# A change to a kernel

A Trainium2 kernel in raw Bass. Each change is traced through the code before it is run; then its result is given, and at the end why.

## The inputs

From the reference program:

~~~python
kernel_name = 'mk_vit_tower_d2_tok_img768_r4_58d432'
~~~

The reference program's inputs, by name, type and shape:

~~~text
x: float32 [64, 3, 224, 224]
L0_tok_W: float32 [192, 768]
L0_tok_b: float32 [192]
L0_attn_ln_w: float32 [192]
L0_attn_w_comp: float32 [192, 128]
L0_attn_w_qkv: float32 [128, 576]
L0_attn_w_reso: float32 [128, 48]
L0_attn_qn_w: float32 [16]
L0_attn_kn_w: float32 [16]
L0_attn_w_outgate: float32 [128, 192]
L0_attn_head_decay: float32 [12]
L0_attn_temperature: float32 [1]
L0_attn_w_proj: float32 [192, 192]
L0_attn_memn_w: float32 [192]
L0_attn_ffn_ln_w: float32 [192]
L0_attn_w1: float32 [192, 512]
L0_attn_w2: float32 [192, 512]
L0_attn_w3: float32 [512, 192]
L0_ffn_ln1_g: float32 [192]
L0_ffn_ln1_b: float32 [192]
L0_ffn_W1: float32 [768, 192]
L0_ffn_b1: float32 [768]
L0_ffn_ln2_g: float32 [768]
L0_ffn_ln2_b: float32 [768]
L0_ffn_W2: float32 [192, 768]
L0_ffn_b2: float32 [192]
L0_ffn_sparsity: float32 []
L1_attn_Wq: float32 [192, 192]
L1_attn_bq: float32 [192]
L1_attn_Wk: float32 [192, 192]
L1_attn_bk: float32 [192]
L1_attn_Wv: float32 [192, 192]
L1_attn_bv: float32 [192]
L1_attn_Wout: float32 [192, 192]
L1_attn_bout: float32 [192]
L1_ffn_w1: float32 [768, 192]
L1_ffn_b1: float32 [768]
L1_ffn_alpha_w1: float32 [768]
L1_ffn_alpha_a1: float32 [192]
L1_ffn_w2: float32 [192, 768]
L1_ffn_b2: float32 [192]
L1_ffn_alpha_w2: float32 [192]
L1_ffn_alpha_a2: float32 [768]
~~~

## The kernel

This version passes the check below. Parts that the changes do not touch are left out, as marked.

~~~python
from contextlib import ExitStack
import numpy as np
import concourse.bass as bass
from concourse import mybir
F32 = mybir.dt.float32
BF16 = mybir.dt.bfloat16
I32 = mybir.dt.int32
ALU = mybir.AluOpType
ACT = mybir.ActivationFunctionType
X = mybir.AxisListType.X
IMAGES, CHANNELS, SIDE, GRID = 64, 3, 224, 14
PATCH = SIDE // GRID
TOKENS = GRID * GRID
D = 192
KT = 2
KP = D // KT
PIX = CHANNELS * PATCH * PATCH
PIX_T = PIX // 128
H, DH = 12, 16
CH = TOKENS // 2
LAT = 128
GH = 512
GJ = GH // 128
HID = 768
HJ = HID // 128
HG = H // 4
EPS_LN, EPS_RMS = 1e-5, 1e-6
ROUND = 1.5 * 2.0 ** 23
QN, QP = -8.0, 7.0
N_W = D * HID
TILES = IMAGES * TOKENS // 128
GROUP, GROUP_C, GROUP_P = 448, 4, 112
GROUPS = IMAGES * TOKENS // GROUP
def reuse(eng, done, n, bufs=2):
    if isinstance(n, int) and n <= bufs:
        return
    eng.wait_ge(done, n - bufs)
def landed(n, buf, dmas=1):
    return (n + (1 - buf)) * (8 * dmas)
class Steps:
    def __init__(self, sem):
        self.sem, self.count = sem, 0
    def begin(self, eng):
        eng.sem_clear(self.sem)
        self.count = 0
    def mark(self, ins):
        self.count += 1
        ins.then_inc(self.sem, 1)
    def wait(self, eng):
        eng.wait_ge(self.sem, self.count)
    def link(self, eng, ins):
        self.mark(ins)
        self.wait(eng)
def pipeline(eng, items, stages, body):
    first = stages + 1
    end = items - (items - first) % 2
    def peeled(step):
        body(*[(step - k + 1, (step - k) % 2) if 0 <= step - k < items else None for k in range(stages)])
    for step in range(first):
        peeled(step)
    with eng.Fori(first, end - 1, 2) as it:
        for u in range(2):
            body(*[(eng.snap(it + (u - k + 1)), (first + u - k) % 2) for k in range(stages)])
    for step in range(end, items + stages - 1):
        peeled(step)
def build(nc, t, out, phases=4):
    ctx = ExitStack()
    def sem(name):
        return nc.alloc_semaphore(name)
    def psum(name):
        return ctx.enter_context(nc.psum_tensor(name, [128, 512], F32))
    with ctx:
        bank = [psum(f"bank{i}") for i in range(8)]
        scratch = [nc.dram_tensor(f"residual_{i}", (IMAGES, TOKENS, D), F32, kind="Internal").ap()
# ... lines 75 to 89 left out
COS = [1.0, -1 / 2, 1 / 24, -1 / 720, 1 / 40320, -1 / 3628800, 1 / 479001600, -1 / 87178291200]
PHASES = 4
class Quantile:
    def __init__(self, nc, ctx, sem):
        def sb(name, shape, dt=F32):
            return ctx.enter_context(nc.sbuf_tensor(name, shape, dt))
# ... lines 96 to 107 left out
def phase_a(nc, t, dst, bank, sem, stored, quant):
    with ExitStack() as ctx:
        def sb(name, shape, dt=F32):
            return ctx.enter_context(nc.sbuf_tensor("a_" + name, shape, dt))
        def s(name):
            return sem("a_" + name)
        C = 2
        ident = sb("ident", [128, 128])
        w_tok = sb("w_tok", [128, PIX_T, D])
        b_tok = sb("b_tok", [CH, D])
# ... lines 118 to 187 left out
        def two_chunks(b):
            return b[:CH, 0:2 * D].rearrange("p (c d) -> p c d", c=C)
# ... lines 190 to 193 left out
        out_p = bank[1][:CH, 0:C * H * (DH + 1)]
        xt_p = bank[1][:KP, 0:KT * TOKENS].rearrange("p (k n) -> p k n", k=KT)
        qkr_p, vg_p = [bank[2], bank[4]], [bank[3], bank[5]]
        qt_p, kt_p = [bank[2], bank[4]], [bank[3], bank[5]]
# ... lines 198 to 205 left out
        xn_ready = s("xn_ready")
        xt_done = s("xn_transposed")
        xt_copied = s("xn_t_ready")
        lat_done = s("latent_projected")
        lat_tanhed = s("latent_tanh")
# ... lines 211 to 249 left out
        down_done = s("down_done")
        hn_ready = s("h_new_ready")
        amp_ready = s("gate_amplitude")
        base_tanhed = s("base_gate_tanh")
# ... lines 254 to 259 left out
        loads = [
            (ident[:], t["ident"]), (w_tok[:], t["w_tok"]), (b_tok[:], t["tok_b"].partition_broadcast(CH)),
            (w_comp[:], t["w_comp"]), (w_lat[:], t["w_lat"]), (w_proj[:], t["w_proj"]),
            (w_gu[:], t["w_gu"]), (w_down[:], t["w_down"]),
# ... lines 264 to 277 left out
        def _(sp):
            with nc.allow_non_contiguous_dma(reason="small vectors by row"):
                for to, of in loads:
                    sp.dma_start(to, of).then_inc(constants, 16)
            def body(s0, s1, s2, s3, s4):
                if s0:
                    n, p = s0
                    reuse(sp, tok_done, n)
                    sp.dma_start(pixels[:, p], t["pixels"][n - 1]).then_inc(pixels_in[p], 16)
                if s4:
                    n, p = s4
                    sp.wait_ge(hn_ready, n)
                    sp.dma_start(dst[n - 1].rearrange("(c p) d -> p c d", c=C), h_new[:, p]).then_inc(stored[p], 16)
            pipeline(sp, IMAGES, 5, body)
            for p in range(2):
                sp.wait_ge(stored[p], 8 * IMAGES)
        @block.tensor
        def _(pe):
            def transpose4(to, of):
                for c in range(C):
                    for k in range(KT):
                        last = pe.transpose(to[:, k, c * CH:(c + 1) * CH], of[:, c, k * KP:(k + 1) * KP],
                                            ident[:CH, :CH])
                return last
            def gate_up(n, j):
                for part in range(2):
                    for k in range(KT):
                        last = pe.matmul(gu_p[j % 2][:, part * TOKENS:(part + 1) * TOKENS],
                                         w_gu[:, k, part, j * 128:(j + 1) * 128], xf_t[:, k, :],
                                         start=(k == 0), stop=(k == KT - 1))
                last.then_inc(gu_done, 1)
            def all_scores(n, p, c):
                for j in range(4):
                    if c:
                        pe.wait_ge(st_masked, (n - 1) * 8 + j + 1)
                    for g in range(HG):
                        r = slice(32 * j, 32 * j + 32)
                        last = pe.matmul(bank[4 + j][:CH, g * CH:(g + 1) * CH],
                                         qk_t[r, p, c, 1, g, :], qk_t[r, p, c, 0, g, :], start=True, stop=True)
                    last.then_inc(st_done, 1)
            def project(c):
                pe.matmul(qkr_p[c][:CH, 0:432], lat[:, c * CH:(c + 1) * CH], w_lat[:, 0:432], start=True, stop=True)
                pe.matmul(vg_p[c][:CH, 0:384], lat[:, c * CH:(c + 1) * CH], w_lat[:, 432:816],
                          start=True, stop=True).then_inc(proj_done, 1)
            def attend(n, p, c):
                for hd in range(H):
                    g, j = hd // 4, hd % 4
                    pe.matmul(out_p[:, (c * H + hd) * 17:(c * H + hd + 1) * 17], scores[:, c, j * HG + g, :],
                              v_f[:, p, c, hd, :], start=(c == 0 and hd == 0), stop=(c == 0),
                              skip_group_check=True)
            def body(s0, s1, s2, s3):
# ... lines 329 to 341 left out
                if s1:
                    n, p = s1
                    pe.wait_ge(xt_copied, n)
                    for k in range(KT):
                        last = pe.matmul(lat_p, w_comp[:, k, :], xn_t[:, k, :], start=(k == 0), stop=(k == KT - 1))
                    last.then_inc(lat_done, 1)
                if s2:
                    pe.wait_ge(qkt_copied, s2[0] * 4)
                    reuse(pe, hn_ready, s2[0], 2)
                    all_scores(*s2, 0)
                if s1:
# ... lines 353 to 372 left out
                if s3:
                    n, p = s3
                    reuse(pe, hn_ready, n, 1)
                    if s2:
                        pe.wait_ge(st_masked, s2[0] * 8)
# ... lines 378 to 390 left out
                if s2:
                    n, p = s2
                    pe.wait_ge(o_ready, n)
                    transpose4(xt_p, o).then_inc(ot_done, 1)
                if s3:
                    n, p = s3
# ... lines 397 to 412 left out
                if s0:
                    n, p = s0
                    pe.wait_ge(xn_ready, n * 2)
                    transpose4(xt_p, xn).then_inc(xt_done, 1)
                if s1:
                    n, p = s1
                    pe.wait_ge(act_read, n * 2)
                    pe.wait_ge(gate_ready, n * 2)
                    for c in range(C):
                        pe.wait_ge(qkf_ready, (n - 1) * 2 + c + 1)
                        for part, to in enumerate((qt_p[c], kt_p[c])):
                            for g in range(HG):
                                last = pe.transpose(to[:, g * CH:(g + 1) * CH],
                                                    qk_f[:, p, c, part * H + 4 * g:part * H + 4 * g + 4, :]
                                                    .rearrange("p a b -> p (a b)"), ident[:CH, :CH])
                            last.then_inc(qkt_done, 1)
                if s3:
# ... lines 430 to 441 left out
                if s2:
                    n, p = s2
                    pe.wait_ge(xf_ready, n)
                    if s0:
                        pe.wait_ge(xt_copied, s0[0])
                    transpose4(xt_p, xf).then_inc(xft_done, 1)
            pe.wait_ge(prepped, 2)
            pipeline(pe, IMAGES, 4, body)
        @block.scalar
        def _(act):
# ... lines 452 to 463 left out
            def tanh_up(n, j):
                act.wait_ge(gu_done, (n - 1) * GJ + j + 1)
                nc.scalar.activation(up_tanh[:, j, :], gu_p[j % 2][:, 0:TOKENS], ACT.Tanh, scale=0.5)\
                    .then_inc(gu_tanhed, 1)
            def body(s0, s1, s2, s3):
# ... lines 469 to 491 left out
                if s2:
                    act.wait_ge(ot_done, s2[0])
                    nc.scalar.copy(o_t[:], xt_p).then_inc(ot_copied, 1)
                if s3:
                    tanh_up(s3[0], 2)
# ... lines 497 to 509 left out
                if s0:
                    n, p = s0
                    act.wait_ge(xt_done, n)
                    nc.scalar.copy(xn_t[:], xt_p).then_inc(xt_copied, 1)
                if s2:
                    n, p = s2
# ... lines 516 to 530 left out
                if s2:
                    act.wait_ge(xft_done, s2[0])
                    nc.scalar.copy(xf_t[:], xt_p).then_inc(xft_copied, 1)
            pipeline(act, IMAGES, 4, body)
        @block.gpsimd
        def _(pool):
            ts, tt = nc.gpsimd.tensor_scalar, nc.gpsimd.tensor_tensor
            def body(s0, s1, s2, s3):
# ... lines 539 to 559 left out
                G = [gate[:, i, :] for i in range(10)]
# ... lines 561 to 572 left out
                def cos_part(n, c):
                    pool.wait_ge(qkn_ready, (n - 1) * 2 + c + 1)
                    for part in range(2):
                        hs = slice(part * H, part * H + H)
                        last = tt(qk_c[:, c, hs, :], qk_n[:, c, hs, :],
                                  rope_cos[:, c, part].unsqueeze(1).broadcast_to([CH, H, DH]), ALU.mult)
                    last.then_inc(qkc_ready, 1)
# ... lines 580 to 591 left out
                if s2:
# ... lines 593 to 595 left out
                    tt(x_r[:], x_r[:], power[:CH, 0:C], ALU.pow).then_inc(xr_ready, 1)
                    reuse(pool, hn_ready, n)
                    tt(h_x1[:, p], h_x0[:, p], attn[:], ALU.add).then_inc(hx_ready, 1)
                if s1:
# ... lines 600 to 626 left out
        def _(dve):
            ts, tt, stt = nc.vector.tensor_scalar, nc.vector.tensor_tensor, nc.vector.scalar_tensor_tensor
            done = [0]
            def prep(ins):
                done[0] += 1
                ins.then_inc(prep_v, 1)
                dve.wait_ge(prep_v, done[0])
# ... lines 634 to 674 left out
            def square_sums(n, c):
                dve.wait_ge(sq_ready, (n - 1) * 2 + c + 1)
                last = nc.vector.tensor_reduce(qk_ms[:, c, :], qk_sq[:, c, :].rearrange("p (n e) -> p n e", e=DH),
                                               X, ALU.add)
                return last
            def gated_ffn(n, j):
                dve.wait_ge(gu_tanhed, (n - 1) * GJ + j + 1)
                stt(up_silu[:, j, :], up_tanh[:, j, :], 1.0, gu_p[j % 2][:, 0:TOKENS], ALU.add, ALU.mult)\
                    .then_inc(silu_ready, 1)
                dve.wait_ge(silu_ready, (n - 1) * GJ + j + 1)
                tt(gated[:, j, :], up_silu[:, j, :], gu_p[j % 2][:, TOKENS:2 * TOKENS], ALU.mult)\
                    .then_inc(gated_ready, 1)
            def norm_x(n, p, c):
                dve.wait_ge(ln_scaled, n)
                ts(xn[:, c, :], h[:, p, c, :], mv[:, p, c, 0:1], r_both[:, p, c:c + 1],
                   ALU.subtract, ALU.mult).then_inc(xn_ready, 1)
            def body(s0, s1, s2, s3):
# ... lines 692 to 806 left out
                if s3:
# ... lines 808 to 816 left out
                    if not (isinstance(n, int) and n <= 2):
                        dve.wait_ge(stored[p], landed(n - 2, p))
                    tt(h_new[:, p], down_p, h_x1[:, p], ALU.add).then_inc(hn_ready, 1)
            pipeline(dve, IMAGES, 4, body)
def phase_b(nc, t, src, dst, bank, sem, arrived, stored, quant):
    with ExitStack() as ctx:
        def sb(name, shape, dt=F32):
            return ctx.enter_context(nc.sbuf_tensor("b_" + name, shape, dt))
        def s(name):
            return sem("b_" + name)
        HALF = HID // 2
        ident = sb("ident", [128, 128])
        w1 = sb("w1", [KP, KT, HID])
        w2 = sb("w2", [128, HJ, D])
# ... lines 831 to 891 left out
        down_done = s("down_done")
        hn_ready = s("h_new_ready")
        steps_p = Steps(s("ln1_steps_on_gpsimd"))
        steps_p2 = Steps(s("ln2_steps_on_gpsimd"))
        src_t = src.rearrange("i n d -> (i n) d").rearrange("(t p) d -> t p d", p=128)
        dst_t = dst.rearrange("i n d -> (i n) d").rearrange("(t p) d -> t p d", p=128)
        loads = [
            (ident[:], t["ident"]), (w1[:], t["f_w1"]), (w2[:], t["f_w2"]),
            (gb1[:, 0, :], t["ln1_g"].rearrange("(k p) -> p k", p=KP)),
            (gb1[:, 1, :], t["ln1_b"].rearrange("(k p) -> p k", p=KP)),
# ... lines 902 to 908 left out
        def _(sp):
            with nc.allow_non_contiguous_dma(reason="small vectors by row"):
                for to, of in loads:
                    sp.dma_start(to, of).then_inc(constants, 16)
            for p in range(2):
                sp.wait_ge(arrived[p], 8 * IMAGES)
            def body(s0, s1, s2, s3):
                if s0:
                    n, p = s0
                    reuse(sp, y_ready, n)
                    reuse(sp, hb_ready, n)
                    sp.dma_start(h_in[:, p], src_t[n - 1]).then_inc(h_loaded[p], 16)
                if s3:
                    n, p = s3
                    sp.wait_ge(hn_ready, n)
                    sp.dma_start(dst_t[n - 1], h_new[:, p]).then_inc(stored[p], 16)
            pipeline(sp, TILES, 4, body)
            for p in range(2):
                sp.wait_ge(stored[p], 8 * TILES)
        @block.tensor
        def _(pe):
            pe.wait_ge(counts_done, 1)
            pe.matmul(bank[0][:, 0:4], quant.ones[:], per[:], start=True, stop=True).then_inc(summed, 1)
            pe.wait_ge(rows_ready, 1)
            for half in range(2):
                for k in range(KT):
                    pe.matmul(up_p[half], beta1[:, k, :], w1[:, k, half * HALF:(half + 1) * HALF],
                              start=(k == 0), stop=(k == KT - 1))
            for j in range(HJ):
                last = pe.matmul(down_p, beta2[:, j, :], w2[:, j, :], start=(j == 0), stop=(j == HJ - 1))
            last.then_inc(beta_done, 1)
            pe.wait_ge(prepped, 1)
            def up(n, p, half):
                if not (isinstance(n, int) and n == 1):
                    pe.wait_ge(z_ready, (n - 1) * 2)
                for k in range(KT):
                    last = pe.matmul(up_p[half], y_t[:, p, k, :], w1[:, k, half * HALF:(half + 1) * HALF],
                                     start=(k == 0), stop=(k == KT - 1))
                last.then_inc(up_done, 1)
            def body(s0, s1, s2):
                if s1:
                    pe.wait_ge(yt_copied, s1[0])
                    up(*s1, 0)
                if s2:
                    n, p = s2
                    pe.wait_ge(gn_ready, n)
                    for half in range(2):
                        for j in range(3):
                            at = (half * 3 + j) * 128
                            last = pe.transpose(gt_p[half][:, j * 128:(j + 1) * 128], gn[:, p, at:at + 128], ident[:])
                        last.then_inc(gt_done, 1)
                if s1:
                    up(*s1, 1)
                if s2:
                    n, p = s2
                    pe.wait_ge(gta_copied, n)
                    pe.wait_ge(gtb_copied, n)
                    reuse(pe, hn_ready, n, 1)
                    for j in range(HJ):
                        last = pe.matmul(down_p, g_t[:, j, :], w2[:, j, :], start=(j == 0), stop=(j == HJ - 1))
                    last.then_inc(down_done, 1)
                if s0:
                    n, p = s0
                    pe.wait_ge(y_ready, n)
                    reuse(pe, yt_copied, n, 1)
                    for k in range(KT):
                        last = pe.transpose(yt_p[:, k, :], y[:, p, k * KP:(k + 1) * KP], ident[:])
                    last.then_inc(yt_done, 1)
            pipeline(pe, TILES, 3, body)
        @block.scalar
        def _(act):
            def gelus(n, p, half):
                act.wait_ge(z_ready, (n - 1) * 2 + half + 1)
                hs = slice(half * HALF, (half + 1) * HALF)
                nc.scalar.activation(gelu[:, p, hs], z[:, hs], ACT.Gelu_apprx_tanh).then_inc(gelu_ready, 1)
            def body(s0, s1, s2):
                if s1:
                    n, p = s1
                    reuse(act, gn_ready, n)
                    gelus(n, p, 0)
                if s2:
                    n, p = s2
                    act.wait_ge(gt_done, (n - 1) * 2 + 1)
                    reuse(act, down_done, n, 1)
                    nc.scalar.copy(g_t[:, 0:3, :].rearrange("p j n -> p (j n)"), gt_p[0]).then_inc(gta_copied, 1)
                if s1:
                    gelus(*s1, 1)
                if s0:
                    n, p = s0
                    act.wait_ge(yt_done, n)
                    if not (isinstance(n, int) and n <= 2):
                        act.wait_ge(up_done, (n - 2) * 2)
                    nc.scalar.copy(y_t[:, p], yt_p).then_inc(yt_copied, 1)
            pipeline(act, TILES, 3, body)
        @block.gpsimd
        def _(pool):
            tt = nc.gpsimd.tensor_tensor
            nc.gpsimd.memset(power[:], -0.5)
            nc.gpsimd.memset(eps[:], EPS_LN)
            pool.wait_ge(least_done, 1)
            nc.gpsimd.partition_all_reduce(least[:, 2:4], least[:, 0:2], 128, bass.bass_isa.ReduceOp.max)\
                .then_inc(least_all, 1)
            pool.wait_ge(prepped, 1)
            def body(s0, s1, s2):
                if s0:
                    n, p = s0
                    steps_p.begin(pool)
                    pool.wait_ge(mv_ready, n)
                    link = lambda ins: steps_p.link(pool, ins)
                    var, R = mv[:, p, 1:2], [r[:, p, i:i + 1] for i in range(4)]
                    link(tt(R[0], var, eps[:], ALU.add))
                    link(tt(R[0], R[0], power[:], ALU.pow))
                    link(tt(R[1], R[0], R[0], ALU.mult))
                    link(tt(R[1], R[1], var, ALU.mult))
                    link(tt(R[1], R[1], eps[:], ALU.add))
                    link(tt(R[2], R[1], power[:], ALU.pow))
                    tt(R[3], R[2], R[0], ALU.mult).then_inc(r_ready, 1)
                if s1:
                    n, p = s1
                    reuse(pool, hn_ready, n)
                    pool.wait_ge(h_loaded[p], landed(n, p))
                    tt(h_b2[:, p], h_in[:, p], b2[:], ALU.add).then_inc(hb_ready, 1)
                    steps_p2.begin(pool)
                    pool.wait_ge(mv2_ready, n)
                    steps_p2.link(pool, tt(r2[:, p], mv2[:, p, 1:2], eps[:], ALU.add))
                    tt(r2[:, p], r2[:, p], power[:], ALU.pow).then_inc(r2_ready, 1)
            pipeline(pool, TILES, 3, body)
        @block.vector
        def _(dve):
            ts, tt, stt = nc.vector.tensor_scalar, nc.vector.tensor_tensor, nc.vector.scalar_tensor_tensor
            prep_v.begin(dve)
            def prep(ins):
                prep_v.link(dve, ins)
# ... lines 1042 to 1087 left out
            def bias(n, half):
                hs = slice(half * HALF, (half + 1) * HALF)
                dve.wait_ge(up_done, (n - 1) * 2 + half + 1)
                tt(z[:, hs], up_p[half], b1[:, hs], ALU.add).then_inc(z_ready, 1)
            def body(s0, s1, s2):
# ... lines 1093 to 1118 left out
                if s2:
# ... lines 1120 to 1122 left out
                    if not (isinstance(n, int) and n <= 2):
                        dve.wait_ge(stored[p], landed(n - 2, p))
                    tt(h_new[:, p], down_p, h_b2[:, p], ALU.add).then_inc(hn_ready, 1)
                if s1:
                    n, p = s1
# ... lines 1128 to 1130 left out
def phase_c(nc, t, src, dst, bank, sem, arrived, stored):
    with ExitStack() as ctx:
        def sb(name, shape, dt=F32):
            return ctx.enter_context(nc.sbuf_tensor("c_" + name, shape, dt))
        def s(name):
            return sem("c_" + name)
        S = IMAGES
        B = 2
        PAIRS = H // 2
        ident = sb("ident", [128, 128])
        w_q = sb("w_q", [KP, KT, HG, 128])
        w_k = sb("w_k", [KP, KT, HG, 128])
# ... lines 1143 to 1204 left out
        hb_ready = s("h_plus_bias")
        hn_ready = s("h_new_ready")
        loads = [
            (ident[:], t["ident"]), (w_q[:], t["w_q"]), (w_k[:], t["w_k"]), (w_v[:], t["w_v"]),
            (w_out[:], t["w_out"]), (b_qk[:, 0, :], t["b_q"]), (b_qk[:, 1, :], t["b_k"]),
            (b_out[:], t["b_out"].partition_broadcast(128)),
        ] + [(b_v[64 * o:64 * o + 64, b, :], t["b_v"][o].partition_broadcast(64)) for o in range(2) for b in range(B)]
        block = ctx.enter_context(nc.Block())
        def rows_of(dram, n, b):
            return dram.rearrange("i (t b) d -> t b i d", b=B)[n - 1, b]
        @block.sync
        def _(sp):
            with nc.allow_non_contiguous_dma(reason="small vectors by row"):
                for to, of in loads:
                    sp.dma_start(to, of).then_inc(constants, 16)
            for p in range(2):
                sp.wait_ge(arrived[p], 8 * TILES)
            def body(s0, s1, s2, s3, s4):
                if s0:
                    n, p = s0
                    reuse(sp, y_ready, n)
                    for b in range(B):
                        sp.dma_start(h_in[64 * b:64 * b + 64, p], rows_of(src, n, b)).then_inc(h_loaded[p], 16)
                if s2:
                    n, p = s2
                    reuse(sp, hb_ready, n)
                    for b in range(B):
                        sp.dma_start(h_res[64 * b:64 * b + 64, p], rows_of(src, n, b)).then_inc(res_loaded[p], 16)
                if s4:
                    n, p = s4
                    sp.wait_ge(hn_ready, n)
                    for b in range(B):
                        sp.dma_start(rows_of(dst, n, b), h_new[64 * b:64 * b + 64, p]).then_inc(stored[p], 16)
            pipeline(sp, TILES, 5, body)
            for p in range(2):
                sp.wait_ge(stored[p], 16 * TILES)
        @block.tensor
        def _(pe):
# ... lines 1243 to 1245 left out
            def project_qk(n, p, w, to, done):
                for g in range(HG):
                    for k in range(KT):
                        last = pe.matmul(to[:, g * 128:(g + 1) * 128], w[:, k, g, :], y_t[:, p, k, :],
                                         start=(k == 0), stop=(k == KT - 1))
                last.then_inc(done, 1)
            def body(s0, s1, s2, s3):
                if s1:
# ... lines 1254 to 1258 left out
                    for k in range(KT):
                        last = pe.transpose(yt_p[:, k, :], y[:, k * KP:(k + 1) * KP], ident[:])
                    last.then_inc(yt_done, 1)
                if s2:
# ... lines 1263 to 1274 left out
                if s3:
                    n, p = s3
                    pe.wait_ge(p_ready, n)
                    for half in range(2):
                        for j in range(3):
                            pair = half * 3 + j
                            last = pe.transpose(pt_p[half][:, j * 128:(j + 1) * 128],
                                                probs[:, p, 2 * pair:2 * pair + 2, :].rearrange("p a b -> p (a b)"),
                                                ident[:])
                        last.then_inc(pt_done, 1)
                if s1:
                    n, p = s1
                    pe.wait_ge(yt_copied, n)
                    reuse(pe, v_ready, n, 1)
                    reuse(pe, hn_ready, n, 3)
                    for o in range(2):
                        for b in range(B):
# ... lines 1292 to 1308 left out
                if s3:
                    n, p = s3
                    pe.wait_ge(a_ready, n)
                    for k in range(KT):
                        last = pe.transpose(yt_p[:, k, :], a[:, k * KP:(k + 1) * KP], ident[:])
                    last.then_inc(at_done, 1)
                if s1:
# ... lines 1316 to 1326 left out
        def _(act):
            def body(s0, s1, s2, s3):
                if s1:
                    n, p = s1
                    act.wait_ge(yt_done, n)
                    reuse(act, k_done, n)
                    nc.scalar.copy(y_t[:, p], yt_p).then_inc(yt_copied, 1)
                if s3:
                    n, p = s3
                    for half in range(2):
                        act.wait_ge(pt_done, (n - 1) * 2 + half + 1)
                        nc.scalar.copy(p_t[:, 3 * half:3 * half + 3, :].rearrange("p j n -> p (j n)"), pt_p[half])\
                            .then_inc(pt_copied, 1)
                if s2:
                    n, p = s2
                    act.wait_ge(diff_ready, n)
                    if not (isinstance(n, int) and n <= 2):
                        act.wait_ge(pt_done, (n - 2) * 2)
                    nc.scalar.activation(probs[:, p], diff[:], ACT.Exp).then_inc(p_ready, 1)
                if s1:
                    n, p = s1
                    act.wait_ge(q_done, n)
                    if not (isinstance(n, int) and n <= 2):
                        act.wait_ge(s_done, (n - 2) * 4)
                    for g in range(HG):
                        last = nc.scalar.activation(q_t[:, p, g, :], q_p[:, g * 128:(g + 1) * 128], ACT.Identity,
                                                    bias=b_qk[:, 0, g:g + 1], scale=DH ** -0.5)
                    last.then_inc(q_ready, 1)
                if s3:
                    n, p = s3
                    act.wait_ge(at_done, n)
                    nc.scalar.copy(a_t[:], yt_p).then_inc(at_copied, 1)
            act.wait_ge(prepped, 1)
            pipeline(act, TILES, 4, body)
        @block.gpsimd
        def _(pool):
            tt = nc.gpsimd.tensor_tensor
            nc.gpsimd.memset(power[:], -0.5)
            nc.gpsimd.memset(eps[:], EPS_LN)
            nc.gpsimd.memset(v[:], 0.0).then_inc(v_preset, 1)
            pool.wait_ge(v_preset, 1)
            for o in range(2):
                last = nc.gpsimd.memset(v[64 * o:64 * o + 64, :, :, :, o, DH:DH + 1], 1.0)
            last.then_inc(v_preset, 1)
            pool.wait_ge(constants, 16 * len(loads))
            def body(s0, s1, s2, s3):
                if s0:
                    n, p = s0
                    steps_p.begin(pool)
                    pool.wait_ge(mv_ready, n)
                    steps_p.link(pool, tt(r[:, p:p + 1], mv[:, p, 1:2], eps[:], ALU.add))
                    tt(r[:, p:p + 1], r[:, p:p + 1], power[:], ALU.pow).then_inc(r_ready, 1)
                if s3:
                    n, p = s3
                    pool.wait_ge(res_loaded[p], landed(n, p, B))
                    reuse(pool, hn_ready, n, 1)
                    tt(h_b[:], h_res[:, p], b_out[:], ALU.add).then_inc(hb_ready, 1)
            pipeline(pool, TILES, 4, body)
        @block.vector
        def _(dve):
            ts, tt = nc.vector.tensor_scalar, nc.vector.tensor_tensor
            dve.wait_ge(constants, 16 * len(loads))
            dve.wait_ge(v_preset, 2)
            ts(b_qk[:, 0, :], b_qk[:, 0, :], DH ** -0.5, None, ALU.mult).then_inc(prepped, 1)
            def body(s0, s1, s2, s3):
                if s0:
                    n, p = s0
                    front_v.begin(dve)
                    dve.wait_ge(h_loaded[p], landed(n, p, B))
                    front_v.link(dve, nc.vector.bn_stats(stats[:], h_in[:, p]))
                    nc.vector.bn_aggr(mv[:, p, :], stats[:]).then_inc(mv_ready, 1)
                if s2:
                    n, p = s2
                    for j in range(4):
                        dve.wait_ge(s_done, (n - 1) * 4 + j + 1)
                        last = nc.vector.tensor_reduce(top[:, 3 * j:3 * j + 3],
                                                       bank[4 + j][:, 0:HG * S].rearrange("p (g n) -> p g n", g=HG),
                                                       X, ALU.max)
                    last.then_inc(top_ready, 1)
                    dve.wait_ge(top_ready, n)
                    reuse(dve, p_ready, n, 1)
                    for j in range(4):
                        last = tt(diff[:, 3 * j:3 * j + 3, :],
                                  bank[4 + j][:, 0:HG * S].rearrange("p (g n) -> p g n", g=HG),
                                  top[:, 3 * j:3 * j + 3].unsqueeze(2).broadcast_to([128, HG, S]), ALU.subtract)
                    last.then_inc(diff_ready, 1)
                if s1:
                    n, p = s1
                    dve.wait_ge(v_done, n)
                    reuse(dve, pv_done, n)
                    for o in range(2):
                        rws = slice(64 * o, 64 * o + 64)
                        last = tt(v[rws, p, :, :, o, 0:DH].rearrange("p b r e -> p (b r) e"),
                                  v_p[rws, :].rearrange("p (r e) -> p r e", e=DH),
                                  b_v[rws].rearrange("p b (r e) -> p (b r) e", e=DH), ALU.add)
                    last.then_inc(v_ready, 1)
                if s0:
                    n, p = s0
                    dve.wait_ge(r_ready, n)
                    reuse(dve, yt_done, n, 1)
                    ts(y[:], h_in[:, p], mv[:, p, 0:1], r[:, p:p + 1], ALU.subtract, ALU.mult).then_inc(y_ready, 1)
                if s3:
                    n, p = s3
                    dve.wait_ge(pv_done, n)
                    o_v = o_p.rearrange("p (h e) -> p h e", e=DH + 1)
                    nc.vector.reciprocal(inv[:], o_v[:, :, DH]).then_inc(inv_ready, 1)
                    dve.wait_ge(inv_ready, n)
                    reuse(dve, at_done, n, 1)
                    tt(a[:].rearrange("p (h e) -> p h e", e=DH), o_v[:, :, 0:DH],
                       inv[:].unsqueeze(2).broadcast_to([128, H, DH]), ALU.mult).then_inc(a_ready, 1)
                if s1:
                    n, p = s1
                    dve.wait_ge(k_done, n)
                    for g in range(HG):
                        last = ts(k_t[:, p, g, :], k_p[:, g * 128:(g + 1) * 128], b_qk[:, 1, g:g + 1], None, ALU.add)
                    last.then_inc(k_ready, 1)
                if s3:
                    n, p = s3
                    dve.wait_ge(out_done, n)
                    dve.wait_ge(hb_ready, n)
                    if not (isinstance(n, int) and n <= 2):
                        dve.wait_ge(stored[p], landed(n - 2, p, B))
                    tt(h_new[:, p], out_p, h_b[:], ALU.add).then_inc(hn_ready, 1)
            pipeline(dve, TILES, 4, body)
def phase_d(nc, t, src, dst, bank, sem, arrived, stored):
    with ExitStack() as ctx:
        def sb(name, shape, dt=F32):
            return ctx.enter_context(nc.sbuf_tensor("d_" + name, shape, dt))
        def s(name):
            return sem("d_" + name)
        C, P = GROUP_C, GROUP_P
        ident = sb("ident", [128, 128], BF16)
        ident_f = sb("ident_f", [128, 128])
        w1 = sb("w1", [KP, KT, HID])
        w2 = sb("w2", [128, HJ, D])
        alpha_w1 = sb("alpha_w1", [KP, HID])
        alpha_w2 = sb("alpha_w2", [128, D])
        alpha_a1 = sb("alpha_a1", [128, D])
        alpha_a2 = sb("alpha_a2", [128, HID])
        inv_w1 = sb("inv_w1", [KP, HID])
        inv_w2 = sb("inv_w2", [128, D])
        q1 = sb("q1", [KP, KT, HID], BF16)
        q2 = sb("q2", [128, HJ, D], BF16)
        cols = sb("cols", [128, 2, HJ])
        b2 = sb("b2", [128, D])
        means = sb("means", [128, 4])
        levels = sb("levels", [128, 3])
        power = sb("power", [128, C])
        eps = sb("eps", [128, C])
        inv_a1 = sb("inv_a1", [128, C])
        h_in = sb("h_in", [P, 2, C, D])
        stats = sb("stats", [P, 2, C, 6])
        mv = sb("mv", [P, 2, C, 2])
        r = sb("r", [P, 2, C])
        y = sb("y", [P, C, D])
        xq = sb("xq", [P, C, D], BF16)
        xq_t = sb("xq_t", [KP, 2, KT, GROUP], BF16)
        g = sb("g", [128, 2, HJ, GROUP])
        hq = sb("hq", [128, 2, HJ, GROUP], BF16)
        h_b = sb("h_b", [P, 2, C, D])
        o = sb("o", [P, C, D])
        h_new = sb("h_new", [P, 2, C, D])
        xt_p = bank[0][:, :].bitcast(BF16)[:KP, 0:KT * GROUP].rearrange("p (k n) -> p k n", k=KT)
        down_p = [bank[5][:P, 0:2 * D], bank[6][:P, 0:2 * D]]
        constants = s("constants_loaded")
        prep_v = Steps(s("prepare_on_vector"))
        prepped = s("prepared")
        preset = s("preset_on_gpsimd")
        h_loaded = [s(f"h_loaded_{i}") for i in range(2)]
        front_v = Steps(s("ln_steps_on_vector"))
        mv_ready = s("ln_stats")
        steps_p = Steps(s("ln_steps_on_gpsimd"))
        r_ready = s("ln_scale")
        xq_ready = s("xq_ready")
        xt_done = s("xq_transposed")
        xt_copied = s("xq_t_ready")
        up_done = s("up_done")
        gelu_ready = s("gelu_ready")
        rounded = s("gelu_rounded")
        scaled = s("hidden_scaled")
        clipped = s("hidden_clipped")
        hq_ready = s("hq_ready")
        hb_ready = s("h_plus_b2")
        down_done = s("down_done")
        o_ready = s("down_scaled")
        hn_ready = s("h_new_ready")
        src_t = src.rearrange("i n d -> (i n) d").rearrange("(t p c) d -> t p c d", p=P, c=C)
        dst_t = dst.rearrange("i n d -> (i n) d").rearrange("(t p c) d -> t p c d", p=P, c=C)
        loads = [
            (ident_f[:], t["ident"]), (w1[:], t["l1_w1"]), (w2[:], t["l1_w2"]),
            (alpha_w1[:], t["alpha_w1"].partition_broadcast(KP)),
            (alpha_w2[:], t["alpha_w2"].partition_broadcast(128)),
            (alpha_a1[:], t["alpha_a1"].partition_broadcast(128)),
            (alpha_a2[:], t["alpha_a2"].partition_broadcast(128)),
            (cols[:, 0, :], t["alpha_w1"].rearrange("(j p) -> p j", p=128)),
            (cols[:, 1, :], t["l1_b1"].rearrange("(j p) -> p j", p=128)),
            (b2[:], t["l1_b2"].partition_broadcast(128)),
        ]
        block = ctx.enter_context(nc.Block())
        @block.sync
        def _(sp):
            with nc.allow_non_contiguous_dma(reason="small vectors by row"):
                for to, of in loads:
                    sp.dma_start(to, of).then_inc(constants, 16)
            for p in range(2):
                sp.wait_ge(arrived[p], 16 * TILES)
            def body(s0, s1, s2, s3, s4):
                if s0:
                    n, p = s0
                    reuse(sp, xq_ready, n)
                    reuse(sp, hb_ready, n)
                    sp.dma_start(h_in[:, p], src_t[n - 1]).then_inc(h_loaded[p], 16)
                if s4:
                    n, p = s4
                    sp.wait_ge(hn_ready, n)
                    sp.dma_start(dst_t[n - 1], h_new[:, p]).then_inc(stored[p], 16)
            pipeline(sp, GROUPS, 5, body)
            for p in range(2):
                sp.wait_ge(stored[p], 8 * GROUPS)
        @block.tensor
        def _(pe):
            pe.wait_ge(prepped, 1)
            def body(s0, s1, s2, s3):
                if s2:
                    n, p = s2
                    pe.wait_ge(xt_copied, n)
                    for j in range(HJ):
                        if j >= 4:
                            pe.wait_ge(gelu_ready, (n - 1) * HJ + j - 3)
                        elif not (isinstance(n, int) and n == 1):
                            pe.wait_ge(gelu_ready, (n - 1) * HJ + min(j - 1, 0) if j < 2 else (n - 1) * HJ)
                        for k in range(KT):
                            last = pe.matmul(bank[1 + j % 4][:, 0:GROUP], q1[:, k, j * 128:(j + 1) * 128],
                                             xq_t[:, p, k, :], start=(k == 0), stop=(k == KT - 1))
                        last.then_inc(up_done, 1)
                if s1:
                    n, p = s1
                    pe.wait_ge(xq_ready, n)
                    reuse(pe, xt_copied, n, 1)
                    for c in range(C):
                        for k in range(KT):
                            last = pe.transpose(xt_p[:, k, c * P:(c + 1) * P], xq[:, c, k * KP:(k + 1) * KP], ident[:P, :P])
                    last.then_inc(xt_done, 1)
                if s3:
                    n, p = s3
                    pe.wait_ge(hq_ready, n)
                    reuse(pe, o_ready, n, 1)
                    for c in range(C):
                        for j in range(HJ):
                            last = pe.matmul(down_p[c // 2][:, (c % 2) * D:(c % 2 + 1) * D],
                                             hq[:, p, j, c * P:(c + 1) * P], q2[:, j, :],
                                             start=(j == 0), stop=(j == HJ - 1))
                    last.then_inc(down_done, 1)
            pipeline(pe, GROUPS, 4, body)
        @block.scalar
        def _(act):
            act.wait_ge(prepped, 1)
            def body(s0, s1, s2, s3):
                if s2:
                    n, p = s2
                    if not (isinstance(n, int) and n <= 2):
                        act.wait_ge(hq_ready, n - 2)
                    for j in range(HJ):
                        act.wait_ge(up_done, (n - 1) * HJ + j + 1)
                        nc.scalar.activation(g[:, p, j, :], bank[1 + j % 4][:, 0:GROUP], ACT.Gelu,
                                             bias=cols[:, 1, j:j + 1], scale=cols[:, 0, j:j + 1]).then_inc(gelu_ready, 1)
                        if j % 3 == 2:
                            G = g[:, p, j - 2:j + 1, :]
                            act.wait_ge(gelu_ready, (n - 1) * HJ + j + 1)
                            nc.scalar.activation(G, G, ACT.Identity, bias=levels[:, 2:3], scale=means[:, 3:4])\
                                .then_inc(scaled, 1)
                if s1:
                    n, p = s1
                    act.wait_ge(xt_done, n)
                    if not (isinstance(n, int) and n <= 2):
                        act.wait_ge(up_done, (n - 2) * HJ)
                    nc.scalar.copy(xq_t[:, p], xt_p).then_inc(xt_copied, 1)
            pipeline(act, GROUPS, 4, body)
        @block.gpsimd
        def _(pool):
            ts, tt = nc.gpsimd.tensor_scalar, nc.gpsimd.tensor_tensor
            nc.gpsimd.memset(power[:], -0.5)
            nc.gpsimd.memset(eps[:], EPS_LN).then_inc(preset, 1)
            pool.wait_ge(prepped, 1)
            def body(s0, s1, s2, s3):
                if s0:
                    steps_p.begin(pool)
                if s3:
                    n, p = s3
                    pool.wait_ge(clipped, n * 2)
                    reuse(pool, down_done, n)
                if s0:
                    n, p = s0
                    pool.wait_ge(mv_ready, n)
                    steps_p.link(pool, tt(r[:, p], mv[:, p, :, 1], eps[:P], ALU.add))
                    steps_p.link(pool, tt(r[:, p], r[:, p], power[:P], ALU.pow))
                    tt(r[:, p], r[:, p], inv_a1[:P], ALU.mult).then_inc(r_ready, 1)
                if s3:
                    n, p = s3
                    ts(hq[:, p], g[:, p], 1.0, -ROUND, ALU.mult, ALU.add).then_inc(hq_ready, 1)
                if s1:
                    n, p = s1
                    pool.wait_ge(h_loaded[p], landed(n, p))
                    reuse(pool, hn_ready, n)
                    tt(h_b[:, p], h_in[:, p], b2[:P].unsqueeze(1).broadcast_to([P, C, D]), ALU.add).then_inc(hb_ready, 1)
            pipeline(pool, GROUPS, 4, body)
        @block.vector
        def _(dve):
            ts, tt = nc.vector.tensor_scalar, nc.vector.tensor_tensor
            prep_v.begin(dve)
            def prep(ins):
                prep_v.link(dve, ins)
            dve.wait_ge(constants, 16 * len(loads))
            dve.wait_ge(preset, 1)
            prep(nc.vector.tensor_reduce(means[:, 0:1], alpha_a1[:], X, ALU.add))
            prep(nc.vector.tensor_reduce(means[:, 1:2], alpha_a2[:], X, ALU.add))
            prep(ts(means[:, 0:1], means[:, 0:1], 1.0 / D, None, ALU.mult))
            prep(ts(means[:, 1:2], means[:, 1:2], 1.0 / HID, None, ALU.mult))
            prep(nc.vector.reciprocal(means[:, 2:4], means[:, 0:2]))
            prep(ts(levels[:, 1:2], means[:, 3:4], -1.0, None, ALU.mult))
            prep(tt(levels[:, 0:1], means[:, 3:4], levels[:, 1:2], ALU.max))
            prep(ts(levels[:, 1:2], levels[:, 0:1], -10.0, QN, ALU.mult, ALU.max))
            prep(ts(levels[:, 0:1], levels[:, 0:1], 10.0, QP, ALU.mult, ALU.min))
            prep(ts(levels[:, 0:2], levels[:, 0:2], ROUND, None, ALU.add))
            prep(nc.vector.memset(levels[:, 2:3], ROUND))
            prep(ts(inv_a1[:], eps[:], 0.0, means[:, 2:3], ALU.mult, ALU.add))
            prep(nc.vector.reciprocal(inv_w1[:], alpha_w1[:]))
            prep(nc.vector.reciprocal(inv_w2[:], alpha_w2[:]))
            prep(tt(w1[:], w1[:], inv_w1[:].unsqueeze(1).broadcast_to([KP, KT, HID]), ALU.mult))
            prep(tt(w2[:], w2[:], inv_w2[:].unsqueeze(1).broadcast_to([128, HJ, D]), ALU.mult))
            for w, q in ((w1, q1), (w2, q2)):
                prep(ts(w[:], w[:], QN, QP, ALU.max, ALU.min))
                prep(ts(q[:], w[:], ROUND, -ROUND, ALU.add, ALU.add))
            prep(ts(cols[:, 0, :], cols[:, 0, :], means[:, 0:1], None, ALU.mult))
            prep(ts(alpha_w2[:], alpha_w2[:], means[:, 1:2], None, ALU.mult))
            nc.vector.tensor_copy(ident[:], ident_f[:]).then_inc(prepped, 1)
            def clip(n, p, half):
                G = g[:, p, 3 * half:3 * half + 3, :]
                dve.wait_ge(scaled, (n - 1) * 2 + half + 1)
                ts(G, G, levels[:, 0:1], levels[:, 1:2], ALU.min, ALU.max).then_inc(clipped, 1)
            def body(s0, s1, s2, s3):
                front_v.begin(dve)
                if s0:
                    n, p = s0
                    dve.wait_ge(h_loaded[p], landed(n, p))
                    for c in range(C):
                        last = nc.vector.bn_stats(stats[:, p, c, :], h_in[:, p, c, :])
                    front_v.link(dve, last)
                    for c in range(C):
                        last = nc.vector.bn_aggr(mv[:, p, c, :], stats[:, p, c, :])
                    last.then_inc(mv_ready, 1)
                if s1:
                    n, p = s1
                    dve.wait_ge(r_ready, n)
                    for c in range(C):
                        last = ts(y[:, c, :], h_in[:, p, c, :], mv[:, p, c, 0:1], r[:, p, c:c + 1], ALU.subtract, ALU.mult)
                    front_v.link(dve, last)
                    front_v.link(dve, ts(y[:], y[:], ROUND, ROUND + QP, ALU.add, ALU.min))
                    reuse(dve, xt_done, n, 1)
                    ts(xq[:], y[:], ROUND + QN, -ROUND, ALU.max, ALU.add).then_inc(xq_ready, 1)
                if s2:
                    clip(*s2, 0)
                if s3:
                    n, p = s3
                    dve.wait_ge(down_done, n)
                    for half in range(2):
                        last = tt(o[:, 2 * half:2 * half + 2, :], down_p[half].rearrange("p (c d) -> p c d", c=2),
                                  alpha_w2[:P].unsqueeze(1).broadcast_to([P, 2, D]), ALU.mult)
                    last.then_inc(o_ready, 1)
                    dve.wait_ge(o_ready, n)
                    dve.wait_ge(hb_ready, n)
                    if not (isinstance(n, int) and n <= 2):
                        dve.wait_ge(stored[p], landed(n - 2, p))
                    tt(h_new[:, p], o[:], h_b[:, p], ALU.add).then_inc(hn_ready, 1)
                if s2:
                    clip(*s2, 1)
            pipeline(dve, GROUPS, 4, body)
def shape_constants():
    f = np.float32
    pos = np.arange(TOKENS, dtype=f)
    freq = (1.0 / 10000.0 ** (np.arange(0, DH, 2, dtype=f) / DH)).astype(f)
    angle = np.outer(pos, freq).astype(f)
    cos = np.concatenate([np.cos(angle)] * 2, -1)
    sin = np.concatenate([-np.sin(angle), np.sin(angle)], -1)
    rope = np.stack([cos, sin], 1).reshape(2, CH, 2, DH).transpose(1, 0, 2, 3)
    key, query = np.meshgrid(np.arange(CH), np.arange(CH), indexing="ij")
    diag = np.repeat(np.eye(4), DH * 2, 0)[:, :, None].repeat(DH + 1, 2)
    return {
        "ident": np.eye(128, dtype=f), "rope": np.ascontiguousarray(rope, f),
        "causal": (key <= query).astype(f), "diag": diag.astype(f),
        "position": (pos + 1).reshape(2, CH).T.astype(f).copy(),
    }
def rows(w, p):
    w = np.asarray(w)
    return np.ascontiguousarray(w.reshape(-1, p, w.shape[1]).transpose(1, 0, 2))
def padded_heads(w):
    w = w.reshape(HG, 4, DH, -1)
    w = np.concatenate([w, np.zeros_like(w)], 2).reshape(HG, 128, -1)
    if w.shape[2] == 1:
        return w.transpose(2, 1, 0)
    return w.transpose(2, 0, 1).reshape(KT, KP, HG, 128).transpose(1, 0, 2, 3)
def kernel(**inputs):
    import concourse.bacc as bacc
    from concourse.bass_utils import run_bass_kernel_spmd
    a = {k: np.asarray(v) for k, v in inputs.items()}
    x = a["x"].reshape(IMAGES, CHANNELS, GRID, PATCH, GRID, PATCH)
    pixels = x.transpose(0, 1, 3, 5, 2, 4).reshape(IMAGES, PIX_T, 128, TOKENS).transpose(0, 2, 1, 3)
    at = "L0_attn_"
    in_order = np.concatenate([np.arange(DH) + DH * (4 * g + j) for j in range(4) for g in range(HG)])
    arrays = {
        "pixels": pixels,
        "w_tok": rows(a["L0_tok_W"].T, 128), "tok_b": a["L0_tok_b"],
        "w_comp": rows(a[at + "w_comp"], KP),
        "w_lat": np.concatenate([a[at + "w_qkv"][:, :2 * D], a[at + "w_reso"], a[at + "w_qkv"][:, 2 * D:],
                                 a[at + "w_outgate"]], 1),
        "w_proj": rows(a[at + "w_proj"], KP),
        "w_gu": np.stack([rows(a[at + "w1"], KP), rows(a[at + "w2"], KP)], 2),
        "w_down": rows(a[at + "w3"], 128),
        "ln_w": a[at + "ln_w"], "qn_w": a[at + "qn_w"], "kn_w": a[at + "kn_w"],
        "head_decay": a[at + "head_decay"], "temperature": a[at + "temperature"],
        "memn_w": a[at + "memn_w"], "ffn_ln_w": a[at + "ffn_ln_w"],
        "q_w1": a["L0_ffn_W1"].reshape(128, -1), "q_w2": a["L0_ffn_W2"].reshape(128, -1),
        "sparsity": a["L0_ffn_sparsity"].reshape(1),
        "f_w1": rows(a["L0_ffn_W1"].T, KP), "f_w2": rows(a["L0_ffn_W2"].T, 128),
        "ln1_g": a["L0_ffn_ln1_g"], "ln1_b": a["L0_ffn_ln1_b"], "ffn_b1": a["L0_ffn_b1"],
        "ln2_g": a["L0_ffn_ln2_g"], "ln2_b": a["L0_ffn_ln2_b"], "ffn_b2": a["L0_ffn_b2"],
        "w_q": padded_heads(a["L1_attn_Wq"]), "w_k": padded_heads(a["L1_attn_Wk"]),
        "b_q": padded_heads(a["L1_attn_bq"][:, None])[0], "b_k": padded_heads(a["L1_attn_bk"][:, None])[0],
        "w_v": rows(a["L1_attn_Wv"].T[:, in_order], KP).reshape(KP, KT, H // 2, 2, DH).transpose(0, 1, 3, 2, 4)
            .reshape(KP, KT, 2, D // 2),
        "b_v": a["L1_attn_bv"][in_order].reshape(H // 2, 2, DH).transpose(1, 0, 2).reshape(2, D // 2),
        "w_out": rows(a["L1_attn_Wout"].T[in_order], KP), "b_out": a["L1_attn_bout"],
        "l1_w1": rows(a["L1_ffn_w1"].T, KP), "l1_w2": rows(a["L1_ffn_w2"].T, 128),
        "l1_b1": a["L1_ffn_b1"], "l1_b2": a["L1_ffn_b2"],
        "alpha_w1": a["L1_ffn_alpha_w1"], "alpha_w2": a["L1_ffn_alpha_w2"],
        "alpha_a1": a["L1_ffn_alpha_a1"], "alpha_a2": a["L1_ffn_alpha_a2"],
        **shape_constants(),
    }
    arrays = {k: np.ascontiguousarray(v) for k, v in arrays.items()}
    nc = bacc.Bacc("TRN2", target_bir_lowering=False, num_devices=1)
    t = {k: nc.dram_tensor(k, v.shape, mybir.dt.from_np(v.dtype), kind="ExternalInput").ap()
         for k, v in arrays.items()}
    out = nc.dram_tensor("out", (IMAGES, TOKENS, D), F32, kind="ExternalOutput").ap()
    build(nc, t, out, phases=PHASES)
    r = run_bass_kernel_spmd(nc, [arrays], core_ids=[0])
    return r.results[0]["out"]
~~~

## The check

Each version is built for the chip and then run in the instruction-level simulator with its race detector on. The run must end, and the outputs must be finite and agree with the reference within bounds. A version can fail by a data race, a semaphore race, a deadlock, NaN or inf, wrong values, a read of memory that it has not written, or a refusal by the build. The simulator fills memory that was never written with NaN and refuses most reads of bytes that still belong to an earlier tile.

## Change 1, to the kernel above

~~~diff
--- before.py
+++ after.py
@@ -1686,6 +1686,7 @@
                     ts(xq[:], y[:], ROUND + QN, -ROUND, ALU.max, ALU.add).then_inc(xq_ready, 1)
                 if s2:
                     clip(*s2, 0)
+                    clip(*s2, 1)
                 if s3:
                     n, p = s3
                     dve.wait_ge(down_done, n)
@@ -1698,8 +1699,6 @@
                     if not (isinstance(n, int) and n <= 2):
                         dve.wait_ge(stored[p], landed(n - 2, p))
                     tt(h_new[:, p], o[:], h_b[:, p], ALU.add).then_inc(hn_ready, 1)
-                if s2:
-                    clip(*s2, 1)
             pipeline(dve, GROUPS, 4, body)
 def shape_constants():
     f = np.float32
~~~

### Trace

1. Inventory. Hunk 1 adds `clip(*s2, 1)` straight after `clip(*s2, 0)` in the vector body of `phase_d`. Hunk 2 removes the same call from the end of that body. The call touches `g[:, p, 3:6, :]`, `levels`, a wait on `scaled` and one increment of `clipped`. No shape, bank, tag or count changes. The one wait that moves is `scaled >= (n-1)*2+2`, now ahead of the s3 block.

2. Trips. `GROUPS` = 64*196/448 = 28 with four stages. At step t, s0 is item t+1, s1 is t, s2 is t-1 and s3 is t-2. Steps 0 to 4 are peeled, the loop covers 5 to 26 and the tail is 27 to 30. Step 29 has only s2 = 28 and s3 = 27; step 30 has only s3 = 28.

3. Can the earlier wait on `scaled` deadlock? At step 10, s2 is item 9, so the vector queue waits for 18. Scalar runs its s2 first and needs `hq_ready` 7 and `up_done` up to 54. PE also runs s2 first and needs `xt_copied` 9 plus `gelu_ready`, which scalar gives chunk by chunk. `xt_copied` 9 follows `xq_ready` 9, issued by vector at step 9. `hq_ready` 7 comes from pool at step 9, which needs `clipped` 14 (vector step 8), `down_done` 5 and `mv_ready` 10 (vector step 9, s0). None needs vector's s3 at step 10.

4. Can the previous step's tails hold those producers? PE at step 9 ends with s3 = 7, needing `hq_ready` 7 and `o_ready` 6; vector gives the latter in step 8. Pool's step 8 tail, `h_b` for item 8, needs `hn_ready` 6, also vector step 8. Both are earlier vector steps, so no cycle forms.

5. Does the delayed s3 close a cycle? At step 10 it is item 8: `down_done` 8 needs PE past s2 = 9, s1 = 10 and `hq_ready` 8. `xq_ready` 10 comes from s1, before the clips. Pool needs `clipped` 16 from step 9 and `mv_ready` 11 from s0 of step 10. All precede it. At the first trips, step 2 clips item 1 with no s3; step 3 clips item 2, then handles item 1. At step 29, `scaled` 56 needs `hq_ready` 26 and `xt_copied` 28, both available. Progress holds.

6. Is `g` still ordered? The clip follows `.then_inc(scaled, 1)` on its own half; the two halves are disjoint. Pool waits `clipped, n * 2` before reading, and scalar rewrites a slot only after `act.wait_ge(hq_ready, n - 2)`. Increment order on `clipped` stays half 0, half 1 per item.

7. Did another access rely on clip 1 coming after `h_new`? `h_b` has `reuse(pool, hn_ready, n)`; `down_p` has `reuse(pe, o_ready, n, 1)`; `h_new` has the `stored` wait; the store waits `hn_ready`. These cross-engine reuses keep their own waits.

8. The single `o` buffer remains. `tt(h_new[:, p], o[:], ...)` reads it and the next trip's `last = tt(o...)` writes it, both on vector. In middle trips `front_v.link` stands between. At step 29 no link runs: earlier, `down_done` 27 implied `clipped` 54, issued behind the `h_new` of item 26. That chain is gone now, since clip 1 is ahead. Step 30 is alike.

9. Is that a hazard? It is a write after a read on one queue, never a read after a write. The Trainium skill calls VectorE strict FIFO and describes a pipeline drain between its operations, warning that this does not make a read after a write visible. Here the old values are wanted by the earlier instruction, which consumes its input in queue order, and at step 29 two clips stand between. The new read of `o` still has `dve.wait_ge(o_ready, n)`. How strictly the race detector treats a same-engine write after read is not stated, so some doubt stays.

10. Does `front_v.begin(dve)` at the next body meet an unfinished increment? Every `front_v.mark` is inside a `link` and is waited at once; clips use `clipped`. No clear is exposed.

11. Weighing. Values are unchanged, the wait graph stays acyclic and the clip operands are the same legal ones. The riskiest access is the tail write of `o` after the preceding `h_new` read, ordered only by the vector queue. The moved access itself is closed by `dve.wait_ge(scaled, (n - 1) * 2 + half + 1)`. The forecast is a pass, with a data race on `o` as the alternative.

Verdict before the run: it passes the check (chance of passing: 69 in 100).

### Result

The version failed with a data race.

~~~text
RaceCondition: Single-core race (core 0)
WRITE(d_o) without proper synchronization with prior op READ(d_o) which is DVE instruction #7678, but this WRITE is only synchronized with DVE instructions through #7677.
Prior Instruction I-7472 : DVE TensorTensor wait:S[residual_D_stored_0]>=208 out=[dt.float32@d_h_new_set:[[1536, 112], [1, 768]]] in=[dt.float32@d_o_set:[[768, 112], [1, 768]], dt.float32@d_h_b_set:[[1536, 112], [1, 768]]] op=AluOpType.add  update:S[d_h_new_ready]++1
Current Instruction I-7475 : DVE TensorTensor wait:S[d_down_done]>=28 out=[dt.float32@d_o_set:[[768, 112], [1, 384]]] in=[dt.float32@bank5_set:[[512, 112], [1, 384]], dt.float32@d_alpha_w2_set:[[192, 112], [0, 2], [1, 192]]] op=AluOpType.mult 
~~~

## Trying a fix

Step 8 found this gap. I-7472, with residual_D_stored_0 at 208, reads `o` for item 27; I-7475, with down_done at 28, writes it. Clip 1 no longer signals behind `h_new`, so `down_done` 28 vouches only through #7677. The write needs `hn_ready` 27.

~~~diff
--- before.py
+++ after.py
@@ -1691,4 +1691,5 @@
                     n, p = s3
                     dve.wait_ge(down_done, n)
+                    reuse(dve, hn_ready, n, 1)
                     for half in range(2):
                         last = tt(o[:, 2 * half:2 * half + 2, :], down_p[half].rearrange("p (c d) -> p c d", c=2),
~~~

`reuse(dve, hn_ready, n, 1)` makes each write of `o` wait for the completed add of the previous item, which is its last reader. Item 1 skips the wait. The awaited increment belongs to an earlier vector instruction whose own waits are already passed, so no cycle arises, and `hn_ready` is never cleared. Both clips stay early. The other buffers keep their own waits; the small remaining risk is a second race hidden by the first. Chance of passing: 92 in 100.

The patched version passed the check.

The run confirms that the added wait closes the reported race and exposes no other; it was not run on a chip. The patch cures the fault and keeps both clips early. It gives up only vector's freedom to start item 28's `o` write before item 27's add has completed; up to step 29 the pool's `reuse(pool, hn_ready, n)` already led to the same order.

## Why change 1 failed

The deciding rule comes from the message: vector queue order alone does not order this write after the read. Before the change, clip 1 of step 29 stood behind the read, and its count led through `hq_ready` to the own wait of the write at step 30. The Trainium skill's VectorE page has a pipeline flush, but an operation that is not held starts earlier; its measured failures are reads after writes, so chip harm stays unsettled.

The trace in hindsight. Steps 8 and 9 reached the right buffer and then let it go. Step 9, though it kept some doubt, leaned on "consumes its input in queue order", although the flush and FIFO statements do not promise completion before a later write. It counted two clips at step 29 and never counted step 30, where no vector compute instruction stands between the read and the write.

Step 8 is right that the `clipped` chain is gone, but it misses that step 29 keeps another cover, so steps 29 and 30 are alike only in losing that chain. At step 28 pool's `h_b` for item 28 runs `reuse(pool, hn_ready, n)`, waiting for 26, before its `hq_ready` 27 of step 29; so `down_done` 27 still implies the read of item 26. At step 29 pool has no s1, so nothing on the way to `down_done` 28 waits for `hn_ready` 27; only the store does. Step 7's list of reuses is right but leaves out `o`. The deadlock steps 3 to 5 recount correctly.

To carry over. When a signalling instruction moves ahead of a read of a reused tile on the same vector queue, trace each later write's waits back to that read in every trip, including the last drain trip, where other stages no longer add waits. Queue order should not stand in for that chain.
